# A change to a kernel

A Trainium2 kernel in Tile for eight cores. Each change is traced through the code before it is run; then its result is given, and at the end why.

## The inputs

From the reference program:

~~~python
kernel_name = 'mk_sandwich_d1_jaxref_r4_a0256f'
_drawn_inputs = setup_float32
def setup_float32(seed: int=0):
    np.random.seed(seed)
    _w = jnp.asarray
    def _L0_attn_setup():
        import jax, jax.numpy as jnp
        import numpy as np
        B, T, HID = (16, 128, 256)
        NH, NKV, D = (8, 4, 128)
        THETA = 10000.0
        def _rotate_half(x):
            x1, x2 = (x[..., :x.shape[-1] // 2], x[..., x.shape[-1] // 2:])
            return jnp.concatenate((-x2, x1), axis=-1)
        key = jax.random.key(0)
        k0, k1, k2, k3, k4 = jax.random.split(key, 5)
        s = 0.02
        return {'hidden_states': jax.random.normal(k0, (B, T, HID), dtype=jnp.float32), 'Wq': s * jax.random.normal(k1, (HID, NH * D), dtype=jnp.float32), 'Wk': s * jax.random.normal(k2, (HID, NKV * D), dtype=jnp.float32), 'Wv': s * jax.random.normal(k3, (HID, NKV * D), dtype=jnp.float32), 'Wo': s * jax.random.normal(k4, (NH * D, HID), dtype=jnp.float32)}
    _L0_attn_in = _L0_attn_setup()
    def _L0_ffn_setup():
        import jax, jax.numpy as jnp
        import numpy as np
        N_EXPERTS = 8
        TOP_K = 2
        D_MODEL = 256
        HIDDEN = 1024
        ROUTED_H = 256
        BATCH, SEQ = (2, 1024)
        key = jax.random.key(0)
        ks = jax.random.split(key, 8)
        std = 0.02
        return {'x': jax.random.normal(ks[0], (BATCH, SEQ, D_MODEL), dtype=jnp.float32), 'w12': std * jax.random.normal(ks[1], (N_EXPERTS, 2 * ROUTED_H, D_MODEL), dtype=jnp.float32), 'w3': std * jax.random.normal(ks[2], (N_EXPERTS, D_MODEL, ROUTED_H), dtype=jnp.float32), 'shared_w1': std * jax.random.normal(ks[3], (HIDDEN, D_MODEL), dtype=jnp.float32), 'shared_w2': std * jax.random.normal(ks[4], (HIDDEN, D_MODEL), dtype=jnp.float32), 'shared_w3': std * jax.random.normal(ks[5], (D_MODEL, HIDDEN), dtype=jnp.float32), 'router_w': std * jax.random.normal(ks[6], (N_EXPERTS, D_MODEL), dtype=jnp.float32), 'expert_bias': jnp.zeros((N_EXPERTS,), dtype=jnp.float32)}
    _L0_ffn_in = _L0_ffn_setup()
    _d = {'L0_attn_hidden_states': _L0_attn_in['hidden_states'], 'L0_attn_Wq': _L0_attn_in['Wq'], 'L0_attn_Wk': _L0_attn_in['Wk'], 'L0_attn_Wv': _L0_attn_in['Wv'], 'L0_attn_Wo': _L0_attn_in['Wo'], 'L0_ffn_w12': _L0_ffn_in['w12'], 'L0_ffn_w3': _L0_ffn_in['w3'], 'L0_ffn_shared_w1': _L0_ffn_in['shared_w1'], 'L0_ffn_shared_w2': _L0_ffn_in['shared_w2'], 'L0_ffn_shared_w3': _L0_ffn_in['shared_w3'], 'L0_ffn_router_w': _L0_ffn_in['router_w'], 'L0_ffn_expert_bias': _L0_ffn_in['expert_bias']}
    _x0 = _d['L0_attn_hidden_states']
    _d['L0_attn_hidden_states'] = jax.random.normal(jax.random.fold_in(jax.random.key(0), 1), (16, 512, 256), dtype=_x0.dtype)
    del _x0
    return _d
def setup_float32(seed=0):
    import zlib
    import numpy as np
    out = dict(_drawn_inputs(seed))
    spreads = {'L0_ffn_expert_bias': (0.0, 0.1)}
    factors = {}
    for name, (base, spread) in spreads.items():
        noise = np.random.default_rng([zlib.crc32(name.encode()), seed]).standard_normal(out[name].shape)
        drawn = base * np.exp(spread * noise) if base else spread * noise
        out[name] = jnp.asarray(drawn.astype(out[name].dtype))
    for name, factor in factors.items():
        out[name] = (out[name] * factor).astype(out[name].dtype)
    return out
def setup_inputs():
    return {k: jnp.asarray(v).astype(jnp.bfloat16) for k, v in setup_float32(0).items()}
~~~

## The kernel

This version passes the check below.

~~~python
from contextlib import ExitStack
import numpy as np
import ml_dtypes
import concourse.bass as bass
from concourse import mybir
from concourse.libnrt import PhysicalAddress, logical_to_physical_core_id
from concourse.replica_groups import get_dma_mask_from_physical
BF = mybir.dt.bfloat16
F = mybir.dt.float32
I32 = mybir.dt.int32
U32 = mybir.dt.uint32
ALU = mybir.AluOpType
ACT = mybir.ActivationFunctionType
ET = mybir.EngineType
AX = mybir.AxisListType
EPS = 1e-5
NH, NKV, T, HID, E = 8, 4, 512, 256, 8
SCALE = 1.0 / float(np.sqrt(128.0))
NT = 15
BAD_AT = 8191.5
def input_shard_spec():
    return {"L0_attn_hidden_states": (("core_a", "core_b", "hbm"), None, None)}
def bf16(a):
    return np.ascontiguousarray(a).astype(ml_dtypes.bfloat16)
def rope_tables():
    d = np.arange(64, dtype=np.float64) * 2.0 / 128.0
    inv = 1.0 / 10000.0**d
    ang = np.outer(inv, np.arange(T, dtype=np.float64))
    cos, sin = np.cos(ang), np.sin(ang)
    return np.stack([bf16(np.concatenate([cos, cos], 0)), bf16(np.concatenate([-sin, sin], 0))], 1)
def small_consts():
    return np.concatenate([bf16(np.eye(128)), bf16(np.triu(np.ones((128, 128)), 1)), bf16(np.ones((128, 128)))], 1)
def route_consts():
    row = np.concatenate([np.arange(8.0), np.arange(4) * 128.0, np.tril(np.ones((8, 8)), -1).ravel(), np.arange(15.0), [0.0]])
    return np.tile(row.astype(np.float32), (128, 1))
def kernel(tc, ins, outs):
    nc = tc.nc
    x = ins["L0_attn_hidden_states"][:, :, :].flatten_outer_dims()
    out = outs[0][:, :, :].flatten_outer_dims()
    cs_d = nc.inline_tensor(rope_tables(), name="ropecs")
    c_d = nc.inline_tensor(small_consts(), name="smallc")
    rc_d = nc.inline_tensor(route_consts(), name="routec")
    XS = [nc.dram_tensor(f"xslots{b}", [NT * 128, 256], BF) for b in range(2)]
    YS = [nc.dram_tensor(f"yslots{b}", [NT * 128, 256], BF) for b in range(2)]
    rx = nc.dram_tensor("rx", [7, 8, 128, 256], BF)
    es = ExitStack()
    with es:
        W = es.enter_context(tc.sbuf_pool(name="w", bufs=1))
        A = es.enter_context(tc.sbuf_pool(name="act", bufs=1))
        P = es.enter_context(tc.psum_pool(name="ps", bufs=1))
        att = ExitStack()
        Q = att.enter_context(tc.sbuf_pool(name="att", bufs=2))
        M = es.enter_context(tc.sbuf_pool(name="tmp", bufs=2, side="right"))
        def big(dt=F, n=1024):
            return P.tile([128, n], dt, name="big", tag="big", bufs=2)
        def sm(dt=F, n=512):
            return P.tile([128, n], dt, name="sm", tag="sm", bufs=4)
        es.enter_context(tc.manual_schedule(engines={ET.SP, ET.PE, ET.Pool, ET.DVE, ET.Activation}))
        xs = A.tile([128, 8, 256], BF, name="xs")
        xv = x.rearrange("(n p) d -> p n d", p=128)
        cst = W.tile([128, 384], BF, name="cst")
        wq = W.tile([128, 2, 1024], BF, name="wq")
        wk = W.tile([128, 2, 512], BF, name="wk")
        wv = W.tile([128, 2, 512], BF, name="wv")
        cs = W.tile([128, 2, T], BF, name="cs")
        wo = W.tile([128, 8, 256], BF, name="wo")
        rw = W.tile([8, 256], BF, name="rw")
        rc = W.tile([128, 92], F, name="rc")
        biasb = W.tile([128, 8], BF, name="biasb")
        nc.sync.dma_start(out=xs[:, 0:2, :], in_=xv[:, 0:2, :])
        nc.scalar.dma_start(out=xs[:, 2:4, :], in_=xv[:, 2:4, :])
        nc.sync.dma_start(out=wk[:], in_=ins["L0_attn_Wk"][:, :].rearrange("(k p) n -> p k n", p=128))
        nc.scalar.dma_start(out=cst[:], in_=c_d[:, :])
        nc.sync.dma_start(out=wq[:, :, 0:512], in_=ins["L0_attn_Wq"][:, 0:512].rearrange("(k p) n -> p k n", p=128))
        nc.sync.dma_start(out=wv[:], in_=ins["L0_attn_Wv"][:, :].rearrange("(k p) n -> p k n", p=128))
        nc.sync.dma_start(out=cs[:], in_=cs_d[:, :, :])
        nc.sync.dma_start(out=xs[:, 4:8, :], in_=xv[:, 4:8, :])
        nc.sync.dma_start(out=wq[:, :, 512:1024], in_=ins["L0_attn_Wq"][:, 512:1024].rearrange("(k p) n -> p k n", p=128))
        nc.sync.dma_start(out=rw[:], in_=ins["L0_ffn_router_w"][:, :])
        ident, upper, ones = cst[:, 0:128], cst[:, 128:256], cst[:, 256:384]
        cosT, sinT = cs[:, 0, :], cs[:, 1, :]
        w1T = W.tile([128, 2, 1024], BF, name="w1T")
        w2T = W.tile([128, 2, 1024], BF, name="w2T")
        w3T = W.tile([128, 8, 256], BF, name="w3T")
        rT = W.tile([128, 2, 16], BF, name="rT")
        weT = W.tile([128, 8, 1536], BF, name="weT")
        neghalf = W.tile([128, 8], F, name="neghalf")
        epst = W.tile([128, 8], F, name="epst")
        zero = W.tile([128, 256], BF, name="zero")
        warm = W.tile([128, 1], F, name="warm")
        nc.vector.memset(zero[:], 0.0)
        nc.vector.memset(epst[:], EPS)
        nc.vector.memset(neghalf[:], -0.5)
        nc.scalar.activation(out=warm[:], in_=epst[:, 0:1], func=ACT.Sqrt)
        pw = sm()
        for _ in range(18):
            nc.tensor.matmul(pw[:, 0:256], lhsT=zero[:, 0:128], rhs=zero[:], start=True, stop=True)
        vsb = Q.tile([128, 8, 4, 130], BF, name="vsb", bufs=1)
        nc.gpsimd.memset(vsb[:, :, :, 128:129], 1.0)
        def load_early():
            nc.sync.dma_start(out=wo[:], in_=ins["L0_attn_Wo"][:, :].rearrange("(k p) n -> p k n", p=128))
            nc.sync.dma_start_transpose(out=w1T[:], in_=ins["L0_ffn_shared_w1"][:, :])
            nc.sync.dma_start_transpose(out=w2T[:], in_=ins["L0_ffn_shared_w2"][:, :])
        def load_late():
            nc.sync.dma_start(out=rc[:], in_=rc_d[:, :])
            nc.sync.dma_start(out=biasb[:], in_=ins["L0_ffn_expert_bias"][:].rearrange("(o e) -> o e", o=1).broadcast_to([128, 8]))
            for b in range(2):
                nc.sync.dma_start(out=XS[b][:, :].rearrange("(n p) d -> p n d", p=128), in_=zero[:, None, :].broadcast_to([128, NT, 256]))
            nc.sync.dma_start_transpose(out=w3T[:], in_=ins["L0_ffn_shared_w3"][:, :])
            for e in range(8):
                nc.sync.dma_start_transpose(out=weT[:, e, 0:1024].rearrange("p (k h) -> p k h", k=2), in_=ins["L0_ffn_w12"][e, :, :])
                nc.sync.dma_start_transpose(out=weT[:, e, 1024:1536].rearrange("p (k h) -> p k h", k=2), in_=ins["L0_ffn_w3"][e, :, :])
        def rstd_of(var_ap, n, tag):
            ve = M.tile([128, n], F, name="ve", tag=f"ve{n}", bufs=4)
            nc.gpsimd.tensor_tensor(out=ve[:], in0=var_ap, in1=epst[:, 0:n], op=ALU.add)
            r = A.tile([128, n], F, name="rs" + tag)
            nc.gpsimd.tensor_tensor(out=r[:], in0=ve[:], in1=neghalf[:, 0:n], op=ALU.pow)
            return r
        def stats(src, mv_out):
            st = M.tile([128, 6], F, name="st", bufs=4)
            nc.vector.bn_stats(out=st[:], in_=src)
            nc.vector.bn_aggr(out=mv_out, in_=st[:])
        xT = A.tile([128, 2, 1024], BF, name="xT")
        qk = Q.tile([128, 2, 12, T], BF, name="qk", bufs=1)
        def ln_in(b):
            mv = A.tile([128, 4, 2], F, name=f"mv1_{b}")
            xh = Q.tile([128, 4, 256], BF, name="xh")
            rs = M.tile([128, 4], F, name="rs1")
            for n in range(4):
                stats(xs[:, 4 * b + n, :], mv[:, n, :])
                yield
            nc.scalar.activation(out=rs[:], in_=mv[:, :, 1], func=ACT.Sqrt, bias=epst[:, 0:1])
            nc.vector.reciprocal(out=rs[:], in_=rs[:])
            yield
            for hh in range(2):
                pt = sm(BF, 1024)
                for n in (2 * hh, 2 * hh + 1):
                    nc.vector.tensor_scalar(out=xh[:, n, :], in0=xs[:, 4 * b + n, :], scalar1=mv[:, n, 0:1], scalar2=rs[:, n : n + 1], op0=ALU.subtract, op1=ALU.mult)
                    for k in range(2):
                        o = k * 256 + (n - 2 * hh) * 128
                        nc.tensor.transpose(pt[:, o : o + 128], xh[:, n, k * 128 : (k + 1) * 128], ident)
                c0 = b * 512 + hh * 256
                nc.scalar.copy(out=xT[:, :, c0 : c0 + 256], in_=pt[:, 0:512].rearrange("p (k t) -> p k t", k=2))
                yield
        turning = []
        def turn_step():
            if turning:
                turning.pop(0)()
        def qk_chunk(b, c, pool_t2):
            p = big()
            for i in range(2):
                h = 2 * c + i
                for k in range(2):
                    wsrc = wq[:, k, h * 128 : (h + 1) * 128] if h < 8 else wk[:, k, (h - 8) * 128 : (h - 7) * 128]
                    nc.tensor.matmul(p[:, i * 512 : (i + 1) * 512], lhsT=wsrc, rhs=xT[:, k, b * 512 : (b + 1) * 512], start=(k == 0), stop=(k == 1))
            sl = slice(2 * c, 2 * c + 2)
            raw = Q.tile([128, 2, T], BF, name="raw", bufs=4)
            swp = Q.tile([128, 2, T], BF, name="swp", bufs=4)
            nc.scalar.copy(out=raw[:], in_=p[:].rearrange("p (i t) -> p i t", i=2))
            nc.sync.dma_start(out=swp[0:64], in_=raw[64:128])
            nc.sync.dma_start(out=swp[64:128], in_=raw[0:64])
            cb = cosT[:, None, :].broadcast_to([128, 2, T])
            sb = sinT[:, None, :].broadcast_to([128, 2, T])
            t1 = Q.tile([128, 2, T], BF, name="t1", bufs=4)
            t2 = Q.tile([128, 2, T], BF, name="t2", bufs=3)
            nc.vector.tensor_tensor(out=t1[:], in0=raw[:], in1=cb, op=ALU.mult)
            def second():
                eng = nc.gpsimd if pool_t2 else nc.vector
                eng.tensor_tensor(out=t2[:], in0=swp[:], in1=sb, op=ALU.mult)
            def both():
                nc.vector.tensor_tensor(out=qk[:, b, sl, :], in0=t1[:], in1=t2[:], op=ALU.add)
            def rest():
                second()
                both()
            if pool_t2:
                turning.extend([second, both])
            else:
                turning.append(rest)
        def v_tile(b, n):
            p = sm()
            for k in range(2):
                nc.tensor.matmul(p[:], lhsT=xT[:, k, (4 * b + n) * 128 : (4 * b + n + 1) * 128], rhs=wv[:, k, :], start=(k == 0), stop=(k == 1))
            nc.scalar.copy(out=vsb[:, 4 * b + n, :, 0:128], in_=p[:].rearrange("p (g d) -> p g d", g=4))
        def qkv(b):
            for ci, c in enumerate([4, 0, 1, 5, 2, 3]):
                qk_chunk(b, c, ci in (2, 4))
                yield
                if ci in (1, 2):
                    for n in (2 * ci - 2, 2 * ci - 1):
                        v_tile(b, n)
                        yield
        osb = A.tile([128, 2, 4, 8, 128], BF, name="osb")
        rl = A.tile([128, 2, 32], F, name="rl")
        rlv = rl[:].rearrange("p b (i h) -> p b i h", i=4)
        PARTS = ([(0, 512)], [(1, 384)], [(2, 256), (3, 128)])
        def attn(b):
            def score(g, widths, ptiles):
                p = big()
                tot = sum(w for _, w in widths)
                pt = Q.tile([128, 2, tot], BF, name=f"pt{widths[0][0]}", bufs=3)
                for i in range(2):
                    off = 0
                    for j, w in widths:
                        nc.tensor.matmul(p[:, i * 512 + off : i * 512 + off + w], lhsT=qk[:, b, 8 + g, j * 128 : (j + 1) * 128], rhs=qk[:, b, 2 * g + i, j * 128 : 512], start=True, stop=True)
                        off += w
                nc.scalar.activation(out=pt[:], in_=p[:].rearrange("p (i t) -> p i t", i=2)[:, :, 0:tot], func=ACT.Exp, scale=SCALE)
                off = 0
                for j, w in widths:
                    nc.gpsimd.affine_select(out=pt[:, :, off : off + 128], in_=pt[:, :, off : off + 128], pattern=[[0, 2], [1, 128]], compare_op=ALU.is_ge, fill=0.0, base=0, channel_multiplier=-1)
                    ptiles.append((pt, off))
                    off += w
            def weighted(g, i, ptiles):
                po = sm()
                for h in range(2):
                    for j in range(i + 1):
                        pt, off = ptiles[j]
                        s = off + (i - j) * 128
                        nc.tensor.matmul(po[:, h * 129 : (h + 1) * 129], lhsT=pt[:, h, s : s + 128], rhs=vsb[:, 4 * b + j, g, 0:129], start=(j == 0), stop=(j == i))
                pov = po[:, 0:258].rearrange("p (h d) -> p h d", h=2)
                r2 = rlv[:, b, i, 2 * g : 2 * g + 2]
                nc.vector.reciprocal(out=r2, in_=pov[:, :, 128])
                nc.vector.tensor_tensor(out=osb[:, b, i, 2 * g : 2 * g + 2, :], in0=pov[:, :, 0:128], in1=r2[:, :, None].broadcast_to([128, 2, 128]), op=ALU.mult)
            prev = []
            for w in PARTS:
                score(0, w, prev)
                yield
            for g in range(4):
                cur = []
                for w, rows in zip(PARTS, ((0, 1), (2,), (3,))):
                    if g < 3:
                        score(g + 1, w, cur)
                    for i in rows:
                        weighted(g, i, prev)
                    yield
                prev = cur
        def range_flag():
            ok = A.tile([128, 64], F, name="ok")
            okb = A.tile([128, 64], BF, name="okb")
            flat = rl[:].rearrange("p b n -> p (b n)")
            nc.vector.tensor_scalar(out=ok[:], in0=flat, scalar1=1e-20, scalar2=None, op0=ALU.is_ge)
            nc.vector.scalar_tensor_tensor(out=okb[:], in0=flat, scalar=1e30, in1=ok[:], op0=ALU.is_le, op1=ALU.mult)
            yield
            pf = sm()
            nc.tensor.matmul(pf[0:1, 0:64], lhsT=ones[:, 0:1], rhs=okb[:], start=True, stop=True)
            cnt = A.tile([1, 1], F, name="okc")
            nc.vector.tensor_reduce(out=cnt[:], in_=pf[0:1, 0:64], axis=AX.X, op=ALU.add)
            bad = flag["bad"] = A.tile([1, 1], I32, name="bad")
            nc.vector.tensor_scalar(out=bad[:], in0=cnt[:], scalar1=BAD_AT, scalar2=None, op0=ALU.is_lt)
            yield
        flag = {}
        def attn_true_max(b, bad):
            rv = nc.values_load(bad[0:1, 0:1], engines=[ET.PE, ET.Activation, ET.DVE, ET.Pool], min_val=0, max_val=1)
            with tc.If(rv > 0):
                for h in range(8):
                    g = h // 2
                    for i in range(4):
                        n = (i + 1) * 128
                        p = sm()
                        nc.tensor.matmul(p[:, 0:n], lhsT=qk[:, b, h, i * 128 : n], rhs=qk[:, b, 8 + g, 0:n], start=True, stop=True)
                        s = Q.tile([128, 512], F, name="fs", tag="t1")
                        nc.scalar.copy(out=s[:, 0:n], in_=p[:, 0:n])
                        nc.gpsimd.affine_select(out=s[:, i * 128 : n], in_=s[:, i * 128 : n], pattern=[[-1, 128]], compare_op=ALU.is_ge, fill=-3.0e38, base=0, channel_multiplier=1)
                        m = M.tile([128, 1], F, name="fm")
                        nc.vector.tensor_reduce(out=m[:], in_=s[:, 0:n], axis=AX.X, op=ALU.max)
                        nc.vector.tensor_scalar(out=s[:, 0:n], in0=s[:, 0:n], scalar1=m[:], scalar2=None, op0=ALU.subtract)
                        pe = Q.tile([128, 512], BF, name="fp", tag="t2")
                        nc.scalar.activation(out=pe[:, 0:n], in_=s[:, 0:n], func=ACT.Exp, scale=SCALE)
                        tp = sm(BF, 1024)
                        for j in range(i + 1):
                            nc.tensor.transpose(tp[:, j * 128 : (j + 1) * 128], pe[:, j * 128 : (j + 1) * 128], ident)
                        ts = Q.tile([128, 512], BF, name="ft", tag="raw", bufs=4)
                        nc.vector.tensor_copy(out=ts[:, 0:n], in_=tp[:, 0:n])
                        po = sm()
                        for j in range(i + 1):
                            nc.tensor.matmul(po[:, 0:129], lhsT=ts[:, j * 128 : (j + 1) * 128], rhs=vsb[:, 4 * b + j, g, 0:129], start=(j == 0), stop=(j == i))
                        rr = M.tile([128, 1], F, name="fr")
                        nc.vector.reciprocal(out=rr[:], in_=po[:, 128:129])
                        nc.vector.tensor_scalar(out=osb[:, b, i, h, :], in0=po[:, 0:128], scalar1=rr[:], scalar2=None, op0=ALU.mult)
        x1 = A.tile([128, 8, 256], F, name="x1")
        nca = A.tile([128, 8], F, name="nca")
        xh2 = A.tile([128, 8, 256], BF, name="xh2")
        x2T = A.tile([128, 2, 1024], BF, name="x2T")
        def post(b):
            mva = A.tile([128, 4, 2], F, name=f"mva{b}")
            mvb = A.tile([128, 4, 2], F, name=f"mvb{b}")
            oTs, pas, rsa = {}, {}, {}
            def turn(i):
                pt = sm(BF, 1024)
                for h in range(8):
                    nc.tensor.transpose(pt[:, h * 128 : (h + 1) * 128], osb[:, b, i, h, :], ident)
                oTs[i] = M.tile([128, 8, 128], BF, name="oT")
                nc.scalar.copy(out=oTs[i][:], in_=pt[:].rearrange("p (h t) -> p h t", h=8))
            rsb = {}
            def project(i):
                n = 4 * b + i
                pa = pas[i] = sm()
                for h in range(8):
                    nc.tensor.matmul(pa[:, 0:256], lhsT=oTs[i][:, h, :], rhs=wo[:, h, :], start=(h == 0), stop=(h == 7))
                stats(pa[:, 0:256], mva[:, i, :])
                rsa[i] = rstd_of(mva[:, i, 1:2], 1, f"a{n}")
            def residual(i):
                n = 4 * b + i
                nc.vector.scalar_tensor_tensor(out=x1[:, n, :], in0=pas[i][:, 0:256], scalar=rsa[i][:], in1=xs[:, n, :], op0=ALU.mult, op1=ALU.add)
                stats(x1[:, n, :], mvb[:, i, :])
                rsb[i] = rstd_of(mvb[:, i, 1:2], 1, f"b{n}")
                nc.vector.scalar_tensor_tensor(out=nca[:, n : n + 1], in0=mva[:, i, 0:1], scalar=-1.0, in1=rsa[i][:], op0=ALU.mult, op1=ALU.mult)
            def normal(i):
                n = 4 * b + i
                nc.vector.tensor_scalar(out=xh2[:, n, :], in0=x1[:, n, :], scalar1=mvb[:, i, 0:1], scalar2=rsb[i][:], op0=ALU.subtract, op1=ALU.mult)
            def flip(i):
                n = 4 * b + i
                pt = sm(BF, 1024)
                for k in range(2):
                    nc.tensor.transpose(pt[:, k * 128 : (k + 1) * 128], xh2[:, n, k * 128 : (k + 1) * 128], ident)
                nc.scalar.copy(out=x2T[:, :, n * 128 : (n + 1) * 128], in_=pt[:, 0:256].rearrange("p (k t) -> p k t", k=2))
            fs = {"T": turn, "A": project, "B": residual, "C": normal, "F": flip}
            for slot in "T0 T1 A0 T2 A1 B0 T3 A2 B1 C0 A3 B2 C1 F0 B3 C2 F1 C3 F2 F3".split():
                fs[slot[0]](int(slot[1]))
                yield slot
        gate = A.tile([128, 8, 2], F, name="gate")
        idx = A.tile([128, 8, 2], I32, name="idx")
        eis = {}
        def route(b):
            pr = sm()
            for i in range(4):
                for k in range(2):
                    nc.tensor.matmul(pr[:, i * 8 : (i + 1) * 8], lhsT=x2T[:, k, (4 * b + i) * 128 : (4 * b + i + 1) * 128], rhs=rT[:, k, 0:8], start=(k == 0), stop=(k == 1))
            sc = M.tile([128, 4, 8], F, name="sc")
            nc.scalar.activation(out=sc[:], in_=pr[:, 0:32].rearrange("p (i e) -> p i e", i=4), func=ACT.Tanh, scale=0.5)
            yield
            nc.vector.tensor_scalar(out=sc[:], in0=sc[:], scalar1=0.5, scalar2=0.5, op0=ALU.mult, op1=ALU.add)
            sel = M.tile([128, 4, 8], F, name="sel")
            nc.vector.tensor_tensor(out=sel[:], in0=sc[:], in1=biasb[:, None, :].broadcast_to([128, 4, 8]), op=ALU.add)
            m8 = M.tile([128, 4, 8], F, name="m8")
            mi = M.tile([128, 4, 8], U32, name="mi")
            for i in range(4):
                nc.vector.max(out=m8[:, i, :], in_=sel[:, i, :])
            for i in range(4):
                nc.vector.max_index(out=mi[:, i, :], in_max=m8[:, i, :], in_values=sel[:, i, :])
            yield
            mf = M.tile([128, 4, 2], F, name="mf")
            nc.vector.tensor_copy(out=mf[:], in_=mi[:, :, 0:2])
            oh = M.tile([128, 4, 2, 8], F, name="oh")
            nc.vector.tensor_tensor(out=oh[:], in0=mf[:, :, :, None].broadcast_to([128, 4, 2, 8]), in1=rc[:, None, None, 0:8].broadcast_to([128, 4, 2, 8]), op=ALU.is_equal)
            ohs = M.tile([128, 4, 8], BF, name="ohs")
            nc.vector.tensor_tensor(out=ohs[:], in0=oh[:, :, 0, :], in1=oh[:, :, 1, :], op=ALU.add)
            yield
            pc = sm()
            for i in range(4):
                nc.tensor.matmul(pc[:, 32:40], lhsT=ones, rhs=ohs[:, i, :], start=(i == 0), stop=(i == 3))
            for i in range(4):
                nc.tensor.matmul(pc[:, i * 8 : i * 8 + 8], lhsT=upper, rhs=ohs[:, i, :], start=True, stop=(i == 0))
                for q in range(i):
                    nc.tensor.matmul(pc[:, i * 8 : i * 8 + 8], lhsT=ones, rhs=ohs[:, q, :], start=False, stop=(q == i - 1))
            gt = M.tile([128, 8, 4], F, name="gt")
            nc.vector.tensor_tensor(out=gt[:], in0=pc[:, 32:40, None].broadcast_to([128, 8, 4]), in1=rc[:, None, 8:12].broadcast_to([128, 8, 4]), op=ALU.is_gt)
            nt = M.tile([128, 8], F, name="nt")
            nc.vector.tensor_reduce(out=nt[:], in_=gt[:], axis=AX.X, op=ALU.add)
            yield
            cm = M.tile([128, 8, 8], F, name="cm")
            nc.vector.tensor_tensor(out=cm[:], in0=nt[:, None, :].broadcast_to([128, 8, 8]), in1=rc[:, 12:76].rearrange("p (a b) -> p a b", a=8), op=ALU.mult)
            first = M.tile([128, 8], F, name="first")
            nc.vector.tensor_reduce(out=first[:], in_=cm[:], axis=AX.X, op=ALU.add)
            pm = M.tile([128, 4, 8], F, name="pm")
            nc.vector.scalar_tensor_tensor(out=pm[:], in0=first[:, None, :].broadcast_to([128, 4, 8]), scalar=128.0, in1=pc[:, 0:32].rearrange("p (i e) -> p i e", i=4), op0=ALU.mult, op1=ALU.add)
            yield
            pp = M.tile([128, 4, 2, 8], F, name="pp")
            nc.vector.tensor_tensor(out=pp[:], in0=oh[:], in1=pm[:, :, None, :].broadcast_to([128, 4, 2, 8]), op=ALU.mult)
            pf = M.tile([128, 4, 2], F, name="pf")
            nc.vector.tensor_reduce(out=pf[:], in_=pp[:], axis=AX.X, op=ALU.add)
            nc.vector.tensor_copy(out=idx[:, 4 * b : 4 * b + 4, :], in_=pf[:])
            yield
            sc_ins = []
            for i in range(4):
                for k in range(2):
                    n = 4 * b + i
                    d = nc.gpsimd.indirect_dma_start(out=XS[b][:, :], out_offset=bass.IndirectOffsetOnAxis(ap=idx[:, n, k : k + 1], axis=0), in_=xh2[:, n, :], in_offset=None)
                    for q in sc_ins:
                        tc.declare_no_dep(d.ins, q, reason="every (token, choice) has a slot of its own")
                    sc_ins.append(d.ins)
                    yield
            last = M.tile([1, 8], F, name="last")
            nc.vector.tensor_tensor(out=last[:], in0=first[0:1, :], in1=nt[0:1, :], op=ALU.add)
            le = M.tile([1, 15, 8], F, name="le")
            nc.vector.tensor_tensor(out=le[:], in0=rc[0:1, 76:91, None].broadcast_to([1, 15, 8]), in1=last[:, None, :].broadcast_to([1, 15, 8]), op=ALU.is_ge)
            ef = M.tile([1, 16], F, name="ef")
            nc.vector.tensor_reduce(out=ef[:, 0:15], in_=le[:], axis=AX.X, op=ALU.add)
            ei = A.tile([1, 16], I32, name=f"ei{b}")
            nc.vector.tensor_scalar(out=ei[:, 0:15], in0=ef[:, 0:15], scalar1=7.0, scalar2=None, op0=ALU.min)
            eis[b] = ei
            yield
            tg = M.tile([128, 4, 2, 8], F, name="tg")
            nc.vector.tensor_tensor(out=tg[:], in0=oh[:], in1=sc[:, :, None, :].broadcast_to([128, 4, 2, 8]), op=ALU.mult)
            nc.vector.tensor_reduce(out=gate[:, 4 * b : 4 * b + 4, :], in_=tg[:], axis=AX.X, op=ALU.add)
            yield
        osend = A.tile([128, 8, 256], BF, name="osend")
        hs_of = {}
        def shared_h(b):
            ts = slice(b * 512, (b + 1) * 512)
            hs = hs_of[b] = C.tile([128, 8, 512], BF, name="hs", bufs=2)
            for j in range(8):
                p = big()
                for half in range(2):
                    for k in range(2):
                        wsrc = (w1T if half == 0 else w2T)[:, k, j * 128 : (j + 1) * 128]
                        nc.tensor.matmul(p[:, half * 512 : (half + 1) * 512], lhsT=wsrc, rhs=x2T[:, k, ts], start=(k == 0), stop=(k == 1))
                s = M.tile([128, 512], BF, name="silu", bufs=3)
                nc.scalar.activation(out=s[:], in_=p[:, 0:512], func=ACT.Silu)
                nc.vector.tensor_tensor(out=hs[:, j, :], in0=s[:], in1=p[:, 512:1024], op=ALU.mult)
                yield
        def shared_y(b, i):
            py = sm()
            for j in range(8):
                nc.tensor.matmul(py[:, 0:256], lhsT=hs_of[b][:, j, i * 128 : (i + 1) * 128], rhs=w3T[:, j, :], start=(j == 0), stop=False)
            return py
        def sparse_load(b):
            xg = C.tile([128, 2, NT * 128], BF, name=f"xg{b}", bufs=1)
            for a, z in ((0, 4), (4, 8), (8, 12), (12, 15)):
                nc.sync.dma_start_transpose(out=xg[:, :, a * 128 : z * 128], in_=XS[b][a * 128 : z * 128, :])
            return xg
        def sparse(b, xg):
            ev = {}
            def load_ids(u):
                if u < len(pairs):
                    t0, w = pairs[u]
                    _, vals = nc.values_load_multi_w_load_instructions(eis[b][0:1, t0 : t0 + w], engines=[ET.PE], min_val=0, max_val=7, skip_runtime_bounds_check_because="a count of experts clamped to 7")
                    ev.update({t0 + q: v for q, v in enumerate(vals)})
            pairs = [(t, min(2, NT - t)) for t in range(0, NT, 2)]
            hps, hTs = {}, {}
            def up(u):
                t0, w = pairs[u]
                p = big()
                for q in range(w):
                    t = t0 + q
                    for k in range(2):
                        nc.tensor.matmul(p[:, q * 512 : (q + 1) * 512], lhsT=xg[:, k, t * 128 : (t + 1) * 128], rhs=weT[:, bass.ds(ev[t], 1), k * 512 : (k + 1) * 512].rearrange("p o m -> p (o m)"), start=(k == 0), stop=(k == 1))
                pv = p[:].rearrange("p (q m) -> p q m", q=2)
                s = M.tile([128, 2, 256], BF, name="silu", bufs=3)
                nc.scalar.activation(out=s[:, 0:w, :], in_=pv[:, 0:w, 0:256], func=ACT.Silu)
                hps[u] = C.tile([128, 2, 256], BF, name="hp", bufs=3)
                nc.vector.tensor_tensor(out=hps[u][:, 0:w, :], in0=s[:, 0:w, :], in1=pv[:, 0:w, 256:512], op=ALU.mult)
            def flip(u):
                w = pairs[u][1]
                pt = sm(BF, 1024)
                for q in range(w):
                    for k in range(2):
                        nc.tensor.transpose(pt[:, (2 * q + k) * 128 : (2 * q + k + 1) * 128], hps[u][:, q, k * 128 : (k + 1) * 128], ident)
                hTs[u] = C.tile([128, 4, 128], BF, name="hT", bufs=3)
                nc.vector.tensor_copy(out=hTs[u][:, 0 : 2 * w, :], in_=pt[:, 0 : 256 * w].rearrange("p (a t) -> p a t", t=128))
            def down(u):
                t0, w = pairs[u]
                py = sm()
                for q in range(w):
                    for k in range(2):
                        nc.tensor.matmul(py[:, q * 256 : (q + 1) * 256], lhsT=hTs[u][:, 2 * q + k, :], rhs=weT[:, bass.ds(ev[t0 + q], 1), 1024 + k * 256 : 1024 + (k + 1) * 256].rearrange("p o m -> p (o m)"), start=(k == 0), stop=(k == 1))
                ys = C.tile([128, 2, 256], BF, name="ys", bufs=3)
                nc.scalar.copy(out=ys[:, 0:w, :], in_=py[:, 0 : 256 * w].rearrange("p (q d) -> p q d", d=256))
                nc.sync.dma_start(out=YS[b][t0 * 128 : (t0 + w) * 128, :].rearrange("(q p) d -> p q d", p=128), in_=ys[:, 0:w, :])
            load_ids(0)
            load_ids(1)
            yield
            for u in range(len(pairs) + 3):
                load_ids(u + 2)
                if u < len(pairs):
                    up(u)
                if 0 <= u - 2 < len(pairs):
                    flip(u - 2)
                if 0 <= u - 3 < len(pairs):
                    down(u - 3)
                yield
        def gather(b, i):
            yg = C.tile([128, 2, 256], BF, name="yg", bufs=4)
            for k in range(2):
                n = 4 * b + i
                nc.gpsimd.indirect_dma_start(out=yg[:, k, :], out_offset=None, in_=YS[b][:, :], in_offset=bass.IndirectOffsetOnAxis(ap=idx[:, n, k : k + 1], axis=0))
            return yg
        mvy = A.tile([128, 8, 2], F, name="mvy")
        rsy = {}
        def gate_diag(n):
            dg = C.tile([128, 2, 128], BF, name="dg", bufs=4)
            for k in range(2):
                nc.vector.tensor_scalar(out=dg[:, k, :], in0=ident, scalar1=gate[:, n, k : k + 1], scalar2=None, op0=ALU.mult)
            return dg
        def add_routed(n, py, dg, yg, tail):
            for k in range(2):
                nc.tensor.matmul(py[:, 0:256], lhsT=dg[:, k, :], rhs=yg[:, k, :], start=False, stop=(k == 1))
            stats(py[:, 0:256], mvy[:, n, :])
            if tail:
                rsy[n] = A.tile([128, 1], F, name=f"rsy{n}")
                nc.scalar.activation(out=rsy[n][:], in_=mvy[:, n, 1:2], func=ACT.Sqrt, bias=epst[:, 0:1])
                nc.vector.reciprocal(out=rsy[n][:], in_=rsy[n][:])
            else:
                rsy[n] = rstd_of(mvy[:, n, 1:2], 1, f"y{n}")
        def finish(n, py):
            acc = C.tile([128, 256], F, name="acc")
            cb = M.tile([128, 1], F, name="cb")
            nc.vector.scalar_tensor_tensor(out=acc[:], in0=py[:, 0:256], scalar=rsy[n][:], in1=x1[:, n, :], op0=ALU.mult, op1=ALU.add)
            nc.vector.scalar_tensor_tensor(out=cb[:], in0=mvy[:, n, 0:1], scalar=rsy[n][:], in1=nca[:, n : n + 1], op0=ALU.mult, op1=ALU.subtract, reverse1=True)
            nc.scalar.activation(out=osend[:, n, :], in_=acc[:], func=ACT.Identity, bias=cb[:])
        def step(gen, count=1):
            for _ in range(count):
                next(gen, None)
        def drain(gen):
            for _ in gen:
                pass
        drain(ln_in(0))
        q0, q1, l1 = qkv(0), qkv(1), ln_in(1)
        step(q0, 3)
        for _ in range(5):
            step(q0)
            step(l1)
            turn_step()
        step(q0)
        drain(l1)
        turn_step()
        drain(q0)
        turn_step()
        prt = sm(BF, 1024)
        for k in range(2):
            nc.tensor.transpose(prt[:, k * 16 : k * 16 + 8], rw[:, k * 128 : (k + 1) * 128], ident[0:8, 0:8])
        nc.vector.tensor_copy(out=rT[:, :, 0:8], in_=prt[:, 0:32].rearrange("p (k e) -> p k e", k=2)[:, :, 0:8])
        load_early()
        a0 = attn(0)
        for t in range(15):
            if t % 3 < 2:
                step(q1)
            step(a0)
            turn_step()
        while turning:
            turn_step()
        load_late()
        a1, p0, r0 = attn(1), post(0), route(0)
        step(a1, 3)
        for t in range(12):
            step(p0, 2)
            step(a1)
            if t >= 10:
                step(r0)
        drain(p0)
        step(r0)
        drain(a1)
        step(r0)
        att.close()
        C = es.enter_context(tc.sbuf_pool(name="moe", bufs=2))
        h0, p1, r1, f = shared_h(0), post(1), route(1), range_flag()
        plan = "p r h p r p h p f p p s h p p f s h p p p p s s h p p p p s h p p p s s h p p s h p s r r h"
        for what in plan.split():
            step({"p": p1, "r": r0, "s": r0, "h": h0, "f": f}[what])
        drain(p1)
        drain(r0)
        drain(h0)
        xg0 = sparse_load(0)
        s0 = sparse(0, xg0)
        step(s0)
        for _ in range(6):
            step(r1)
            step(s0)
        drain(s0)
        drain(r1)
        xg1 = sparse_load(1)
        yg0 = [gather(0, i) for i in range(4)]
        h1 = shared_h(1)
        s1 = sparse(1, xg1)
        step(s1)
        step(h1, 4)
        step(s1, 3)
        pys = {}
        for i in range(4):
            dg = gate_diag(i)
            pys[i] = shared_y(0, i)
            add_routed(i, pys[i], dg, yg0[i], False)
            step(s1)
            finish(i, pys[i])
        drain(s1)
        def own_store(a, z):
            nc.sync.dma_start(out=out[a * 128 : z * 128, :].rearrange("(n p) d -> p n d", p=128), in_=osend[:, a:z, :])
        own_store(0, 4)
        rxp = rx[:, :, :, :].rearrange("r n p d -> r p n d")
        od = out.rearrange("(r n p) d -> r n p d", p=128, n=8)
        pieces = [(0, 4), (4, 6), (6, 8)]
        with tc.collective(replica_groups=[list(range(8))], shared_outs=[rx[:, :, :, :]], shared_ins=[xg1[:]], sems=len(pieces)) as cc:
            def ship(which):
                for arm in tc.SwitchCoreId([ET.Pool, ET.SP]):
                    rank = arm.logical % 8
                    base = arm.logical - rank
                    def phys(r):
                        return PhysicalAddress.from_phys(logical_to_physical_core_id(base + r, arm.node_id_4), node_id=arm.node_id_4)
                    if not rank and 0 in which:
                        cc.wait_entry_barrier(synchronizes=[])
                    for pi in which:
                        a, z = pieces[pi]
                        if rank:
                            dst = phys(0)
                            cc.remote_dma(
                                rxp[rank - 1, :, a:z, :],
                                osend[:, a:z, :],
                                remote_sem=cc.sems[pi],
                                pid=dst.pnc,
                                routing_id=dst.rid,
                                dma_engine_mask=get_dma_mask_from_physical(arm.pa.phys, dst.phys),
                            )
                        else:
                            tot = sum(bin(get_dma_mask_from_physical(phys(r).phys, arm.pa.phys)).count("1") for r in range(1, 8))
                            cc.wait_inc(cc.sems[pi], tot, acquire=[rx[:, a:z, :, :]])
                            if pi == 0:
                                for r in range(1, 8):
                                    nc.sync.dma_start(out=od[r, a:z, :, :], in_=rx[r - 1, a:z, :, :])
                            else:
                                nc.sync.dma_start(out=od[1:8, a:z, :, :], in_=rx[:, a:z, :, :])
            ship([0])
            yg1 = [gather(1, i) for i in range(4)]
            drain(h1)
            for i in range(4):
                pys[i] = shared_y(1, i)
            dgs = [gate_diag(4 + i) for i in range(4)]
            for i in range(4):
                add_routed(4 + i, pys[i], dgs[i], yg1[i], True)
                if i:
                    finish(3 + i, pys[i - 1])
                if i == 2:
                    own_store(4, 6)
            finish(7, pys[3])
            own_store(6, 8)
            ship([1, 2])
~~~

## The check

Each version is built for the chip and then run in the instruction-level simulator with its race detector on. The run must end, and the outputs must be finite and agree with the reference within bounds. A version can fail by a data race, a semaphore race, a deadlock, NaN or inf, wrong values, a read of memory that it has not written, or a refusal by the build. The simulator fills memory that was never written with NaN and refuses most reads of bytes that still belong to an earlier tile. Tile gives a tile its slot at its first write; tiles of one tag take their slots in the order in which the code first writes them, while other ready work may be reordered; a deadlock over slots is found when the kernel is built.

## Change 1, to the kernel above

~~~diff
--- before.py
+++ after.py
@@ -172,10 +172,10 @@
             def rest():
                 second()
                 both()
-            if pool_t2:
-                turning.extend([second, both])
-            else:
-                turning.append(rest)
+            def pooled():
+                second()
+                turning.insert(1, both)
+            turning.append(pooled if pool_t2 else rest)
         def v_tile(b, n):
             p = sm()
             for k in range(2):
@@ -183,7 +183,7 @@
             nc.scalar.copy(out=vsb[:, 4 * b + n, :, 0:128], in_=p[:].rearrange("p (g d) -> p g d", g=4))
         def qkv(b):
             for ci, c in enumerate([4, 0, 1, 5, 2, 3]):
-                qk_chunk(b, c, ci in (2, 4))
+                qk_chunk(b, c, ci in (1, 3, 5))
                 yield
                 if ci in (1, 2):
                     for n in (2 * ci - 2, 2 * ci - 1):
@@ -505,16 +505,19 @@
                 pass
         drain(ln_in(0))
         q0, q1, l1 = qkv(0), qkv(1), ln_in(1)
-        step(q0, 3)
-        for _ in range(5):
-            step(q0)
-            step(l1)
-            turn_step()
+        step(q0)
+        step(l1, 5)
+        step(q0, 5)
+        turn_step()
+        step(q0)
+        turn_step()
         step(q0)
         drain(l1)
         turn_step()
-        drain(q0)
-        turn_step()
+        step(q0, 2)
+        for _ in range(10):
+            turn_step()
+            step(q1)
         prt = sm(BF, 1024)
         for k in range(2):
             nc.tensor.transpose(prt[:, k * 16 : k * 16 + 8], rw[:, k * 128 : (k + 1) * 128], ident[0:8, 0:8])
@@ -522,10 +525,8 @@
         load_early()
         a0 = attn(0)
         for t in range(15):
-            if t % 3 < 2:
-                step(q1)
+            turn_step()
             step(a0)
-            turn_step()
         while turning:
             turn_step()
         load_late()
~~~

### Trace

1. The hunks in order.
- `qk_chunk`: the deferred work of a Pool chunk was two adjacent entries `[second, both]`. It becomes one entry `pooled`, which runs `second` and puts `both` back at index 1 of `turning`. Tags touched: t1 (bufs 4), t2 (bufs 3), swp (bufs 4), and `qk`.
- `qkv`: Pool chunks become ci 1, 3, 5 instead of 2 and 4.
- Prologue: a new order of `step(q0)`, `step(l1)` and `turn_step()`, and all of q1 moves before `attn(0)` in ten trips of `turn_step(); step(q1)`.
- The `a0` loop loses `step(q1)`, and its `turn_step()` comes before `step(a0)`.

2. What one `next` on `qkv` does. The chunk yields once, and after ci 1 and ci 2 there are two v tiles, each with a yield. The ten steps are therefore: 1 chunk 0; 2 chunk 1; 3 v0; 4 v1; 5 chunk 2; 6 v2; 7 v3; 8 chunk 3; 9 chunk 4; 10 chunk 5. Below, q1's chunks are numbered 6 to 11 and follow the same pattern. Odd numbers are pooled (p) and even ones are rest (r). A re-queued `both` is written b.

3. Lifetimes. t1 is written at once in `qk_chunk` by `nc.vector.tensor_tensor(out=t1[:], in0=raw[:], in1=cb, op=ALU.mult)`. Its only reader is `both`, also on `nc.vector`, so a t1 slot is held until that chunk's `both`. swp is held until `second`. t2 is held from `second` to `both`. raw is read only by the two swp DMAs and the t1 multiply.

4. The prologue by hand.
- `step(q0)`: chunk 0, turning [r0].
- `step(l1, 5)`: four stats yields and the Sqrt/reciprocal yield of `ln_in(1)`; turning is unchanged.
- `step(q0, 5)`: steps 2 to 6, chunks 1 and 2; [r0, p1, r2]. t1 live: 0, 1, 2.
- `turn_step()`: r0 runs; [p1, r2]. t1 live: 1, 2.
- `step(q0)`: v3.
- `turn_step()`: p1 runs `second` on Pool, and `insert(1, both)` gives [r2, b1]. t1 of chunk 1 is still live.
- `step(q0)`: chunk 3; [r2, b1, p3]. t1 live: 1, 2, 3.
- `drain(l1)`, then `turn_step()`: r2 runs; [b1, p3]. t1 live: 1, 3.
- `step(q0, 2)`: chunks 4 and 5; [b1, p3, r4, p5]. t1 live: 1, 3, 4, 5, which is four of four. From a free pool, chunk 5 can take the slot chunk 2 gave up. If slots instead went strictly in rotation, chunk 5 would want chunk 1's slot already; the finding need not rest on that.

5. The ten-trip loop.
- Trip 1: b1 runs, so t1 live is 3, 4, 5. `step(q1)` is chunk 6; live 3, 4, 5, 6. turning [p3, r4, p5, r6].
- Trip 2: `turn_step()` pops p3. It runs only `second` of chunk 3 and leaves [r4, b3, p5, r6]. No `both` has run, so t1 live is still 3, 4, 5, 6. `step(q1)` is q1's second step, chunk 7, whose t1 multiply needs a fifth slot.

Can any slot come free before that multiply? The four holders need b3, r4, p5's `both` and r6. r4 is issued in trip 3, b3 in trip 4, and the others later. All four readers are DVE instructions written after chunk 7's multiply, which is itself a DVE instruction.

6. Would the scheduler put r4 ahead of chunk 7's multiply and so free a slot? The kernel opens `tc.manual_schedule(engines={ET.SP, ET.PE, ET.Pool, ET.DVE, ET.Activation})`, which lists DVE. Its name and engine list indicate that DVE keeps code order, though the exact rule lies in the builder, not in the printed lines. If DVE keeps code order, a multiply that waits for a slot holds everything behind it. In code order the multiply waits for a release that depends on an add queued behind it: a cycle on one engine.

7. Did the former order also reach five? Its prologue ran r0 after v1, r1 after chunk 2, then both entries of chunk 2 before chunk 3. At most three t1 tiles were live there. In the `a0` loop one `turn_step()` followed each t, with two q1 steps in three, and the backlog stayed below four. The former schedule therefore does not show that five live tiles are accepted; the pooled entry and the faster q1 steps cause the excess.

8. The other tags at trip 2. `second` has run for chunks 0 to 3, so swp live is 4, 5, 6, 7: four of four, no stall. t2 live is only chunk 3's. Earlier, r2's `second` wrote t2 while chunk 1's t2 was live: two of three. raw is released by immediate readers. Only t1 overflows.

9. Does the overflow recur? Trip 3: r4, v; trip 4: b3, v, leaving [p5, r6, p7]. Trip 5: p5, then chunk 8; t1 live 5, 6, 7, 8, four. Trips 6 and 7 run r6 and b5. Trip 8: p7 and chunk 9, live 7, 8, 9. Trip 9: r8, chunk 10. Trip 10: b7, chunk 11. The peak of five occurs in trip 2 alone.

10. Were that trip to get through, are the values right? `qk` for b = 0 is finished by b5 in trip 7, before `attn(0)` is built. The remainder [p9, r10, p11] drains inside the `a0` loop: p9, r10, b9, p11 (`insert(1)` into an empty list simply appends) and b11. Every b = 1 chunk is thus written before `attn(1)`. All ten q1 steps happen, so vsb for b = 1 is written. `drain(l1)` writes xT's b = 1 half before chunk 6 reads it. The Pool multiply has SBUF operands only, which GpSimd may access. No value fault appears.

11. Weighing. The first problem met is chunk 7's t1 multiply in trip 2, with all four t1 slots held by tiles whose readers come later on the same engine. With DVE in code order this is a slot deadlock, which the build would find. What remains open is whether the builder might hoist the ready r4 past it; nothing else found would fail. A deadlock over the t1 tag is expected.

Verdict before the run: it deadlocks (chance of passing: 15 in 100).

### Result

The version deadlocked.

~~~text
concourse.bass_interp.DeadlockException: Deadlock detected!
Tile t1_367 (needed by I-369, InstTensorTensor from kernel.py::166) is waiting for a slot of tag 't1' (without tag= or offset=, a tile's tag is its name) of pool 'att' (bufs=4); all of that tag's slots are held by t1_295, t1_326, t1_339, t1_353.
Tile swp_388 (needed by I-390, InstDMACopy from kernel.py::160) is waiting for a slot of tag 'swp' (without tag= or offset=, a tile's tag is its name) of pool 'att' (bufs=4); all of that tag's slots are held by swp_322, swp_335, swp_349, swp_363.
Tile raw_441 (needed by I-443, InstTensorCopy from kernel.py::159) is waiting for a slot of tag 'raw' (without tag= or offset=, a tile's tag is its name) of pool 'att' (bufs=4); all of that tag's slots are held by raw_362, raw_387, raw_412, raw_427.
Tile big_465 (needed by I-467, InstMatmult from kernel.py::204) is waiting for a slot of tag 'big' (without tag= or offset=, a tile's tag is its name) of pool 'ps' (bufs=2); all of that tag's slots are held by big_436, big_457.
If the tiles on a line above must be live at the same time, raise bufs= for their tag or give some of them another tag.
Core 0, ins I-370, InstTensorTensor from kernel.py::169 deadlocked waiting for instruction I-369, InstTensorTensor from kernel.py::166 to start in instruction I-370
Core 0, ins I-371, InstTensorTensor from kernel.py::171 deadlocked waiting for instruction I-370, InstTensorTensor from kernel.py::169 to complete in instruction I-371
Core 0, ins I-376, InstTensorTensor from kernel.py::171 deadlocked waiting for instruction I-371, InstTensorTensor from kernel.py::171 to start in instruction I-376
Core 0, ins I-381, InstTensorTensor from kernel.py::169 deadlocked waiting for instruction I-370, InstTensorTensor from kernel.py::169 to start in instruction I-381
Core 0, ins I-391, InstDMACopy from kernel.py::161 deadlocked waiting for instruction I-390, InstDMACopy from kernel.py::160 to start in instruction I-391
[cut]
~~~

## Trying a fix

Step 5 found it: I-369 is chunk 7's t1 multiply, needing t1_367 while t1_295, t1_326, t1_339 and t1_353 belong to chunks 3 to 6. I-370 and I-371, chunk 4's release, queue behind it. One more turn before the ten trips must retire chunk 4 first.

~~~diff
--- before.py
+++ after.py
@@ -516,4 +516,5 @@
         turn_step()
         step(q0, 2)
+        turn_step()
         for _ in range(10):
             turn_step()
~~~

The added turn runs b1, trip 1 runs p3 and trip 2 runs r4 before chunk 7, so t1 holds chunks 3, 5, 6 and 7: four of four. Later peaks are three. At most three swp and two t2 tiles are live, and raw frees at once, so the other reported waits should vanish. No space is added, and the queue still empties before attn(1). The remaining risk is a hidden fault in the new order. Chance of passing: 91 in 100.

The patched version passed the check.

The pass confirms that one more turn suffices; the patched version was not run on a chip. It cures the fault, at the price of slack: each deferred entry from `b1` on runs one turn earlier relative to q1. "One more turn before the ten trips must retire chunk 4 first" is too strong: that turn runs `b1`, trip 2 then runs `r4`, and `bufs=5` on `t1`, not tried here, would by the count of step 5 also give chunk 7 its slot, at more SBUF.

## Why change 1 failed

A tile holds its slot until its last reader, and DVE here keeps code order, so at each DVE producer the tiles of its tag whose last readers are still to come on DVE, its own included, must fit `bufs`. At chunk 7's `t1` multiply there are five of them against `bufs=4`. The first half comes from the slot rule, the second from the message. The former prologue left only chunk 5's entry queued before the first q1 step, so no such backlog of `t1` tiles arose.

On a chip. The build stops while the instructions are being ordered, so no program exists and nothing reaches a chip.

The trace in hindsight. One step proved false in part: the end of step 7 blames the faster q1 steps, but the former `a0` loop also stepped q1 at t = 0 and t = 1, which issue chunks 6 and 7. The excess comes from the four `t1` tiles that the new prologue leaves live, and from trip 2's turn, which runs only `second` and frees none. Step 5 decided it, and its count holds.

Step 6 rested on a guess, that `manual_schedule` with DVE listed keeps code order; I-370 waiting for I-369 to start settles it. Step 4's doubt about strict rotation of slots is moot, since the named holders are the four of step 5. Step 7's "At most three t1 tiles" is a loose bound; the former prologue peaks at two. The pass of the patched version agrees with steps 8 and 10, which found no overflow in another tag and no value fault.

To carry over. When a change defers a tile's last reader or issues its producers faster, count the live tiles of that tag at every producer, in code order of the manually scheduled engine, against `bufs`; a producer that needs one more slot than exists deadlocks if the releasing readers follow it on the same engine, or wait for something that does.
